# A change to a kernel

A Trainium2 kernel in Tile for eight cores. Each change is traced through the code before it is run; then its result is given, and at the end why.

## The inputs

From the reference program:

~~~python
kernel_name = 'mk_adj_resnorm_d4_adj_r2_ca4e2f'
~~~

The reference program's inputs, by name, type and shape, before any split over the cores:

~~~text
x: bfloat16 [1354, 256]
adj: bfloat16 [1354, 1354]
L0_gnn_weight: bfloat16 [256, 256]
L1_gnn_W_sa: bfloat16 [256, 256]
L1_gnn_a_sa: bfloat16 [1, 512]
L1_gnn_W_gcnb: bfloat16 [256, 256]
L1_gnn_b_gcnb: bfloat16 [256]
L1_gnn_Wa: bfloat16 [1, 512]
L1_gnn_ba: bfloat16 [1]
L1_gnn_Wb: bfloat16 [1, 512]
L1_gnn_bb: bfloat16 [1]
L2_gnn_W: bfloat16 [256, 256]
L2_gnn_b: bfloat16 [256]
L3_gnn_W_stack: bfloat16 [2, 256, 512]
~~~

## The kernel

This version passes the check below.

~~~python
import numpy as np
import concourse.bass as bass
from concourse import mybir
from concourse.masks import make_identity
A = mybir.AluOpType
F = mybir.ActivationFunctionType
BF = mybir.dt.bfloat16
F32 = mybir.dt.float32
X = mybir.AxisListType.X
ET = mybir.EngineType
NK = 11
PB = 42
KB = 112
L = 128 + PB
TAIL = 1242
BIG = 1e30
EPS = 1e-5
COL = [128 * k for k in range(8)] + [1024, 1136, TAIL]
KP = [128] * 8 + [KB] * 3
TILES = ((0, 128), (1, PB))
BANKS = ((0, 3), (3, 6), (6, 8), (8, 11))
def input_shard_spec():
    return {}
def kernel(tc, ins, outs):
    nc = tc.nc
    V, S, G, PE, SP = nc.vector, nc.scalar, nc.gpsimd, nc.tensor, nc.sync
    x, adj, out = ins["x"], ins["adj"], outs[0]
    pid = SP.partition_id()
    vtab = np.ones((8, PB, 1), np.float32)
    for c in range(8):
        for r in range(14):
            if 14 * c + r < 6:
                vtab[c, 28 + r, 0] = 0.0
    vt_dram = nc.inline_tensor(vtab, name="own_valid")
    from contextlib import ExitStack
    with ExitStack() as es:
        cst = es.enter_context(tc.sbuf_pool(name="cst", bufs=1))
        wk = es.enter_context(tc.sbuf_pool(name="wk", bufs=2))
        psd = es.enter_context(tc.psum_pool(name="psd", bufs=1))
        pss = es.enter_context(tc.psum_pool(name="pss", bufs=7))
        def ct(shape, dt, name):
            return cst.tile(shape, dt, name=name)
        def ps(bf=False):
            if bf:
                return pss.tile([128, 1024], BF, name="ps")
            return pss.tile([128, 512], F32, name="ps")
        XA, XB, XTA, XTB = {}, {}, {}, {}
        for n in (1, 2):
            XA[n] = ct([128, 2, 8, 128], BF, f"xga{n}")
        for n in (3, 4, 5):
            XA[n] = ct([128, 8, 256], BF, f"xga{n}")
        for n in (1, 2, 3, 4, 5):
            XB[n] = ct([KB, 3, 256], BF, f"xgb{n}")
        for n in (3, 4):
            XTA[n] = ct([128, 2, 8, 128], BF, f"xtga{n}")
            XTB[n] = ct([128, 2, 3, KB], BF, f"xtgb{n}")
        srgA = ct([128, 8, 2], F32, "srgA")
        srgB = ct([KB, 3, 2], F32, "srgB")
        cdA = ct([128, 8], F32, "cdA")
        cdB = ct([PB, 8], F32, "cdB")
        shared = [t[:] for d in (XA, XB, XTA, XTB) for t in d.values()] + [srgA[:], srgB[:], cdA[:], cdB[:]]
        cc = es.enter_context(tc.collective(replica_groups=[list(range(8))], shared_outs=shared, sems=24))
        es.enter_context(tc.manual_schedule(engines={ET.PE, ET.Activation, ET.DVE, ET.Pool, ET.SP}))
        sems = iter(cc.sems)
        def bcast(dst, src, pat, rearrange=False):
            s = next(sems)
            kw = {"rearrange": pat} if rearrange else {"repeat": pat}
            inc = cc.remote_dma_broadcast_einops(dst, src, remote_sem=s, sizes={"r": 14} if "r)" in pat else None, **kw)
            cc.wait_inc(s, inc, acquire=[dst])
        w0 = ct([128, 2, 256], BF, "w0")
        xa = ct([128, NK, 256], BF, "xa")
        ar = ct([128, 1354], BF, "ar")
        br = ct([PB, 1354], BF, "br")
        x0 = ct([128, 2, 256], BF, "x0")
        adjv = adj[1024:1248, :].rearrange("(k c r) n -> c k r n", c=8, r=14)
        adjt = adj[TAIL:1354, :].rearrange("(c r) n -> c r n", r=14)
        xv = x[1024:1248, :].rearrange("(k c r) n -> c k r n", c=8, r=14)
        xt = x[TAIL:1354, :].rearrange("(c r) n -> c r n", r=14)
        wsa = ct([128, 2, 256], BF, "wsa")
        abc = ct([128, 512], BF, "abc")
        S.preload_act_table_set("exp_and_others")
        S.dma_start(out=w0[:], in_=ins["L0_gnn_weight"].rearrange("(h p) f -> p h f", p=128))
        S.dma_start(out=xa[:, 0:4, :], in_=x[0:512, :].rearrange("(k p) f -> p k f", p=128))
        SP.dma_start(out=ar[:, 0:768], in_=adj[bass.ds(pid * 128, 128), 0:768])
        SP.dma_start(out=br[0:28, :], in_=adjv[bass.ds(pid, 1), :, :, :])
        SP.dma_start(out=br[28:42, :], in_=adjt[bass.ds(pid, 1), :, :])
        SP.dma_start(out=ar[:, 768:1354], in_=adj[bass.ds(pid * 128, 128), 768:1354])
        SP.dma_start(out=xa[:, 4:8, :], in_=x[512:1024, :].rearrange("(k p) f -> p k f", p=128))
        SP.dma_start(out=xa[0:KB, 8:10, :], in_=x[1024:1248, :].rearrange("(k p) f -> p k f", p=KB))
        SP.dma_start(out=xa[0:KB, 10, :], in_=x[TAIL:1354, :])
        SP.dma_start(out=wsa[:], in_=ins["L1_gnn_W_sa"].rearrange("(h p) f -> p h f", p=128))
        SP.dma_start(out=abc[:], in_=ins["L1_gnn_a_sa"][:, :].broadcast_to([128, 512]))
        SP.dma_start(out=x0[:, 0, :], in_=x[bass.ds(pid * 128, 128), :])
        SP.dma_start(out=x0[0:28, 1, :], in_=xv[bass.ds(pid, 1), :, :, :])
        SP.dma_start(out=x0[28:42, 1, :], in_=xt[bass.ds(pid, 1), :, :])
        ownv = ct([PB, 1], F32, "ownv")
        SP.dma_start(out=ownv[:], in_=vt_dram[bass.ds(pid, 1), :, :])
        zer = ct([128, 512], BF, "zer")
        V.memset(zer[:], 0.0)
        ident = ct([128, 128], BF, "ident")
        make_identity(nc, ident[:])
        adjT = ct([128, NK, L], BF, "adjT")
        V.memset(adjT[96:128, 8:11, :], 0.0)
        onesb = ct([128, 128], BF, "onesb")
        V.memset(onesb[:], 1.0)
        vones = ct([128, 128], BF, "vones")
        V.memset(vones[:], 1.0)
        V.memset(vones[0:6, :], 0.0)
        epsc = ct([128, 1], F32, "epsc")
        V.memset(epsc[:], EPS)
        mhalf = ct([128, 1], F32, "mhalf")
        V.memset(mhalf[:], -0.5)
        srs = ct([128, 2], F32, "srs")
        V.memset(srs[:, 0:1], 1.0)
        V.memset(srs[:, 1:2], -0.01)
        rcd = ct([128, 2], F32, "rcd")
        w3 = ct([128, 2, 2, 512], BF, "w3")
        SP.dma_start(out=w3[:], in_=ins["L3_gnn_W_stack"].rearrange("l (h p) f -> p l h f", p=128))
        wb = ct([128, 2, 258], BF, "wb")
        SP.dma_start(out=wb[:, :, 0:256], in_=ins["L1_gnn_W_gcnb"].rearrange("(h p) f -> p h f", p=128))
        wab = ct([128, 4, 2], BF, "wab")
        SP.dma_start(out=wab[:, :, 0:1], in_=ins["L1_gnn_Wa"].rearrange("o (q p) -> p q o", p=128))
        SP.dma_start(out=wab[:, :, 1:2], in_=ins["L1_gnn_Wb"].rearrange("o (q p) -> p q o", p=128))
        bias1 = ct([128, 258], BF, "bias1")
        G.memset(bias1[:], 0.0)
        SP.dma_start(out=bias1[0:1, 0:256], in_=ins["L1_gnn_b_gcnb"][:].unsqueeze(0))
        SP.dma_start(out=bias1[0:1, 256:257], in_=ins["L1_gnn_ba"][:].unsqueeze(0))
        SP.dma_start(out=bias1[0:1, 257:258], in_=ins["L1_gnn_bb"][:].unsqueeze(0))
        w2 = ct([128, 2, 256], BF, "w2")
        SP.dma_start(out=w2[:], in_=ins["L2_gnn_W"].rearrange("(h p) f -> p h f", p=128))
        b2 = ct([128, 256], BF, "b2")
        SP.dma_start(out=b2[:], in_=ins["L2_gnn_b"][:].unsqueeze(0).broadcast_to([128, 256]))
        onef = ct([1, 1], F32, "onef")
        V.memset(onef[:], 1.0)
        arm = ct([128, 1354], BF, "arm")
        brm = ct([PB, 1354], BF, "brm")
        bigm = ct([128, NK, L], BF, "bigm")
        maskT = ct([128, NK, L], BF, "maskT")
        dg = ct([128, 2, 128], BF, "dg")
        V.memset(dg[:, 1, 0:PB], 0.0)
        dummy = psd.tile([128, 512], F32, name="dummy")
        def fill(n, N=512):
            for _ in range(n):
                PE.matmul(dummy[:, 0:N], lhsT=zer[:, 0:128], rhs=zer[:, 0:N], start=True, stop=True, skip_group_check=True)
        fill(7)
        ba = ct([128, NK, 256], BF, "ba")
        V.tensor_scalar(out=ba[:, 0:4, :], in0=xa[:, 0:4, :], scalar1=0.0, scalar2=None, op0=A.is_gt)
        V.tensor_scalar(out=brm[:], in0=br[:], scalar1=0.0, scalar2=None, op0=A.not_equal)
        V.tensor_scalar(out=arm[:], in0=ar[:], scalar1=0.0, scalar2=None, op0=A.not_equal)
        sw = ct([128, 2, 256], BF, "sw")
        S.activation(sw[:], w0[:], F.Sign)
        bwT = ct([128, 2, 256], BF, "bwT")
        pt = ps(True)
        for h in range(2):
            for q in range(2):
                PE.transpose(pt[:, h * 256 + q * 128:h * 256 + q * 128 + 128], sw[:, q, h * 128:h * 128 + 128], ident[:])
        S.copy(bwT[:].rearrange("p h f -> p (h f)"), pt[:, 0:512])
        fill(2)
        for gi, (k0, k1) in enumerate(BANKS):
            pt = ps(True)
            Pk = KP[k0]
            for k in range(k0, k1):
                o = (k - k0) * L
                PE.transpose(pt[0:Pk, o:o + 128], ar[:, COL[k]:COL[k] + Pk], ident[:])
            for k in range(k0, k1):
                o = (k - k0) * L
                PE.transpose(pt[0:Pk, o + 128:o + L], br[:, COL[k]:COL[k] + Pk], ident[0:PB, 0:PB])
            dst = adjT[0:Pk, k0:k1, :].rearrange("p k i -> p (k i)")
            n = (k1 - k0) * L
            if gi % 2 == 0:
                V.tensor_copy(dst, pt[0:Pk, 0:n])
            else:
                S.copy(dst, pt[0:Pk, 0:n])
        V.memset(adjT[0:6, 10, :], 0.0)
        V.tensor_scalar(out=ba[:, 4:8, :], in0=xa[:, 4:8, :], scalar1=0.0, scalar2=None, op0=A.is_gt)
        V.tensor_scalar(out=ba[0:KB, 8:11, :], in0=xa[0:KB, 8:11, :], scalar1=0.0, scalar2=None, op0=A.is_gt)
        def aggmm(pt, h, k, lhs, mat):
            PE.matmul(pt[h][:, 0:L], lhsT=lhs, rhs=mat[0:KP[k], k, :],
                      start=(k == 0), stop=(k == NK - 1), skip_group_check=True)
        def pair():
            return ps(), ps()
        def evac2(pt, name):
            st = wk.tile([128, L], BF, name=name + "0"), wk.tile([128, L], BF, name=name + "1")
            V.tensor_copy(st[0][:], pt[0][:, 0:L])
            S.copy(st[1][:], pt[1][:, 0:L])
            return st
        def dense(st, t, w_of, n, extra=None):
            P = TILES[t][1]
            pt = ps()
            for h in range(2):
                PE.matmul(pt[0:P, 0:n], lhsT=st[h][:, 128 * t:128 * t + P], rhs=w_of(h),
                          start=(h == 0), stop=(h == 1 and extra is None), skip_group_check=True)
            if extra is not None:
                extra(pt, P, t)
            return pt
        def wt(shape, dt, name):
            return wk.tile(shape, dt, name=name)
        def ln_stats(y, t, P):
            st = wt([128, 6], F32, f"bst{t}")
            mv = wt([128, 2], F32, f"bmv{t}")
            V.bn_stats(st[0:P], y)
            return st, mv
        def ln_aggr(st, mv, t, P, pool):
            rs = wt([128, 1], F32, f"brs{t}")
            V.bn_aggr(mv[0:P], st[0:P])
            if pool:
                V.tensor_scalar(out=mv[0:P, 1:2], in0=mv[0:P, 1:2], scalar1=EPS, scalar2=None, op0=A.add)
                G.tensor_tensor(out=rs[0:P], in0=mv[0:P, 1:2], in1=mhalf[0:P], op=A.pow)
            else:
                S.activation(rs[0:P], mv[0:P, 1:2], F.Ln, bias=epsc[0:P])
                S.activation(rs[0:P], rs[0:P], F.Exp, scale=-0.5)
            return rs
        def ln_apply(y, mv, rs, P, dst):
            V.tensor_scalar(out=dst, in0=y, scalar1=mv[0:P, 0:1], scalar2=rs[0:P], op0=A.subtract, op1=A.mult)
        def tv(T, t, h):
            P = TILES[t][1]
            return T[:, 256 * t + h * P:256 * t + (h + 1) * P]
        def pe_T(xs, t):
            P = TILES[t][1]
            pt = ps(True)
            for h in range(2):
                PE.transpose(pt[:, h * P:h * P + P], xs[0:P, t, h * 128:h * 128 + 128], ident[0:P, 0:P])
            return pt
        M = ct([128, 2, 2, 256], BF, "M")
        def m_T(l):
            wT = wt([128, 4, 256], BF, "wT")
            for g in range(2):
                pt = ps(True)
                for q in range(2):
                    for h in range(2):
                        PE.transpose(pt[:, q * 256 + h * 128:q * 256 + h * 128 + 128],
                                     w3[:, l, h, (2 * g + q) * 128:(2 * g + q) * 128 + 128], ident[:])
                dst = wT[:, 2 * g:2 * g + 2, :].rearrange("p a b -> p (a b)")
                S.copy(dst, pt[:, 0:512])
            return wT
        def m_mm(l, wT):
            pt = ps()
            for h in range(2):
                for q in range(2):
                    PE.matmul(pt[:, h * 256:h * 256 + 256], lhsT=wT[:, q, h * 128:h * 128 + 128], rhs=wT[:, 2 + q, :],
                              start=(h == 0 and q == 0), stop=(q == 1), skip_group_check=True)
            S.copy(M[:, l].rearrange("p a b -> p (a b)"), pt[:])
        wlr = ct([128, 2, 2], F32, "wlr")
        junk = ct([128, 256], F32, "junk")
        wlb = ct([128, 2, 128], BF, "wlb")
        wrb = ct([128, 2, 128], BF, "wrb")
        p0 = pair()
        for k in range(NK):
            for h in range(2):
                aggmm(p0, h, k, ba[0:KP[k], k, h * 128:h * 128 + 128], adjT)
        def wvec(s):
            for h in range(2):
                V.tensor_tensor_reduce(out=junk[:], in0=wsa[:, h, :], in1=abc[:, s * 256:s * 256 + 256],
                                       op0=A.mult, op1=A.add, scale=1.0, scalar=0.0, accum_out=wlr[:, h, s:s + 1])
        wvec(1)
        for h in range(2):
            V.tensor_scalar(out=wrb[:, h, :], in0=ident[:], scalar1=wlr[:, h, 1:2], scalar2=None, op0=A.mult)
        ownvb = ct([PB, 1], BF, "ownvb")
        V.tensor_copy(ownvb[:], ownv[:])
        pwr = ps()
        for h in range(2):
            PE.matmul(pwr[:, h * 128:h * 128 + 128], lhsT=onesb[:], rhs=wrb[:, h, :], start=(h == 0), stop=True, skip_group_check=True)
        wrr = ct([128, 256], F32, "wrr")
        t0 = evac2(p0, "aggs")
        wvec(0)
        fill(1)
        po = [dense(t0, t, lambda h: bwT[:, h, :], 256) for t in range(2)]
        S.copy(wrr[:], pwr[:, 0:256])
        wT0 = m_T(0)
        fill(3)
        pC = ps()
        for k in range(NK):
            PE.matmul(pC[0:KP[k], k:k + 1], lhsT=arm[:, COL[k]:COL[k] + KP[k]], rhs=onesb[:, 0:1], start=(k == 0), stop=False, skip_group_check=True)
        for k in range(NK):
            PE.matmul(pC[0:KP[k], k:k + 1], lhsT=brm[:, COL[k]:COL[k] + KP[k]], rhs=ownvb[:], start=False, stop=True, skip_group_check=True)
        cds = ct([128, NK], F32, "cds")
        x1 = ct([128, 2, 256], BF, "x1")
        x1T = ct([128, 340], BF, "x1T")
        sro = ct([128, 2, 2], F32, "sro")
        srr = ct([128, 2], F32, "srr")
        y = [wt([128, 256], F32, f"y{t}") for t in range(2)]
        def y_l0(t, P):
            V.scalar_tensor_tensor(out=y[t][0:P], in0=po[t][0:P, 0:256], scalar=0.0, in1=x0[0:P, t, :], op0=A.max, op1=A.add)
        def sr(t, P):
            V.tensor_tensor_reduce(out=junk[0:P], in0=x1[0:P, t, :], in1=wrr[0:P], op0=A.mult, op1=A.add,
                                   scale=1.0, scalar=0.0, accum_out=srr[0:P, t:t + 1])
            V.tensor_scalar(out=sro[0:P, t, :], in0=srs[0:P], scalar1=srr[0:P, t:t + 1], scalar2=None, op0=A.mult)
        y_l0(0, 128)
        stA, mvA = ln_stats(y[0][:], 0, 128)
        rsA = ln_aggr(stA, mvA, 0, 128, True)
        y_l0(1, PB)
        ln_apply(y[0][:], mvA, rsA, 128, x1[:, 0, :])
        bcast(XA[1][:, 0], x1[:, 0, 0:128], "R p f -> S p R f")
        bcast(XA[1][:, 1], x1[:, 0, 128:256], "R p f -> S p R f")
        stB, mvB = ln_stats(y[1][0:PB], 1, PB)
        rsB = ln_aggr(stB, mvB, 1, PB, True)
        pt = pe_T(x1, 0)
        S.copy(x1T[:, 0:256], pt[:, 0:256])
        for h in range(2):
            V.tensor_scalar(out=wlb[:, h, :], in0=onesb[:], scalar1=wlr[:, h, 0:1], scalar2=None, op0=A.mult)
        ln_apply(y[1][0:PB], mvB, rsB, PB, x1[0:PB, 1, :])
        fill(2)
        pt = pe_T(x1, 1)
        S.copy(x1T[:, 256:340], pt[:, 0:84])
        sr(0, 128)
        bcast(srgA[:], sro[:, 0, :], "R p f -> S p R f")
        bcast(XB[1][:], x1[0:PB, 1, :], "R (k r) f -> S (R r) k f")
        V.tensor_scalar(out=bigm[:], in0=adjT[:], scalar1=0.0, scalar2=BIG, op0=A.is_equal, op1=A.mult)
        slb = ct([128, L], F32, "slb")
        psl = ps()
        for h in range(2):
            for t, P in TILES:
                PE.matmul(psl[:, 128 * t:128 * t + P], lhsT=wlb[:, h, :], rhs=tv(x1T, t, h), start=(h == 0 and t == 0), stop=(h == 1), skip_group_check=True)
        S.copy(slb[:], psl[:, 0:L])
        eg = ct([1, L], F32, "eg")
        fill(1)
        def x1k(k, h):
            return XA[1][:, h, k, :] if k < 8 else XB[1][:, k - 8, h * 128:h * 128 + 128]
        pT = pair()
        pU = pair()
        pR = ps()
        for h in range(2):
            for k in range(8):
                aggmm(pT, h, k, x1k(k, h), adjT)
        for h in range(2):
            for k in range(8, NK):
                aggmm(pT, h, k, x1k(k, h), adjT)
        eT = ct([128, NK, L], BF, "eT")
        def extra1(pt, P, t):
            for h in range(2):
                PE.matmul(pt[0:P, 256:258], lhsT=tv(x1T, t, h), rhs=wab[:, 2 + h, :], start=False, stop=False, skip_group_check=True)
            PE.matmul(pt[0:P, 0:258], lhsT=onesb[:, 0:P], rhs=bias1[:], start=False, stop=True, skip_group_check=True)
        for k in range(NK):
            K = KP[k]
            u = wk.tile([128, L], F32, name="u", bufs=4)
            sg = srgA[:, k, :] if k < 8 else srgB[:, k - 8, :]
            V.scalar_tensor_tensor(out=u[0:K], in0=slb[0:K], scalar=sg[:, 0:1], in1=bigm[0:K, k, :], op0=A.add, op1=A.max)
            S.activation(eT[0:K, k, :], u[0:K], F.Exp, bias=sg[:, 1:2], scale=-0.99)
            if k == 1:
                sr(1, PB)
                bcast(srgB[:], sro[0:PB, 1, :], "R (k r) f -> S (R r) k f")
            if k == 3:
                V.tensor_copy(cds[:, 0:8], pC[:, 0:8])
                V.tensor_copy(cds[0:KB, 8:11], pC[0:KB, 8:11])
                bcast(cdA[:], cds[:, 0:8], "R p S -> S p R", rearrange=True)
                bcast(cdB[:], cds[0:KB, 8:11], "R (S r) k -> S (k r) R", rearrange=True)
            PE.matmul(pR[:, 0:L], lhsT=onesb[0:K, :], rhs=eT[0:K, k, :], start=(k == 0), stop=(k == NK - 1), skip_group_check=True)
            for kk in ([k - 1] if k > 0 else []) + ([k] if k == NK - 1 else []):
                for h in range(2):
                    aggmm(pU, h, kk, x1k(kk, h), eT)
        V.tensor_copy(wb[:, :, 256:258], wab[:, 0:2, :])
        S.activation(eg[:], slb[0:1, :], F.Exp, scale=0.01)
        Ts = evac2(pT, "aggs")
        pBt = [dense(Ts, t, lambda h: wb[:, h, :], 258, extra1) for t in range(2)]
        V.tensor_scalar(out=maskT[:], in0=adjT[:], scalar1=0.0, scalar2=None, op0=A.not_equal)
        Rrow = ct([1, L], F32, "Rrow")
        V.scalar_tensor_tensor(out=Rrow[:], in0=eg[:], scalar=EPS, in1=pR[0:1, 0:L], op0=A.mult, op1=A.add)
        Us = evac2(pU, "aggs2")
        def row_to_cols(pt, row, c0):
            for t, P in TILES:
                PE.matmul(pt[0:P, c0 + t:c0 + t + 1], lhsT=row[0:1, 128 * t:128 * t + P], rhs=onef[:], start=(c0 == 0 and t == 0), stop=True, skip_group_check=True)
        pRc = ps()
        row_to_cols(pRc, Rrow, 0)
        pAt = [dense(Us, t, lambda h: wsa[:, h, :], 256) for t in range(2)]
        th, cab, zb, rr = {}, {}, {}, {}
        for t, P in TILES:
            th[t] = wt([128, 2], F32, f"th{t}")
            cab[t] = wt([128, 2], F32, f"cab{t}")
            zb[t] = wt([128, 256], F32, f"zb{t}")
            rr[t] = wt([128, 1], F32, f"rr{t}")
            S.activation(th[t][0:P], pBt[t][0:P, 256:258], F.Tanh, scale=0.5)
        for t, P in TILES:
            V.tensor_scalar(out=cab[t][0:P, 1:2], in0=th[t][0:P, 1:2], scalar1=1.0, scalar2=None, op0=A.add)
        for t, P in TILES:
            V.reciprocal(rr[t][0:P], pRc[0:P, t:t + 1])
        for t, P in TILES:
            V.scalar_tensor_tensor(out=cab[t][0:P, 0:1], in0=th[t][0:P, 0:1], scalar=1.0, in1=rr[t][0:P], op0=A.add, op1=A.mult)
            S.activation(zb[t][0:P], pBt[t][0:P, 0:256], F.Copy, scale=cab[t][0:P, 1:2])
        x2 = ct([128, 2, 256], BF, "x2")
        pDr = ps()
        for k in range(NK):
            PE.matmul(pDr[:, 0:L], lhsT=onesb[0:KP[k], :], rhs=maskT[0:KP[k], k, :], start=(k == 0), stop=(k == NK - 1), skip_group_check=True)
        Drow = ct([1, L], F32, "Drow")
        pD = ps()
        y = [wt([128, 256], F32, f"y{t}") for t in range(2)]
        tz = [wt([128, 256], F32, f"tz{t}") for t in range(2)]
        def z_l1(t, P):
            V.scalar_tensor_tensor(out=zb[t][0:P], in0=pAt[t][0:P, 0:256], scalar=cab[t][0:P, 0:1], in1=zb[t][0:P], op0=A.mult, op1=A.add)
            S.activation(tz[t][0:P], zb[t][0:P], F.Tanh, scale=0.25)
        def y_l1(t, P):
            V.scalar_tensor_tensor(out=y[t][0:P], in0=tz[t][0:P], scalar=0.5, in1=x1[0:P, t, :], op0=A.mult, op1=A.add)
        z_l1(0, 128)
        z_l1(1, PB)
        S.copy(Drow[:], pDr[0:1, 0:L])
        row_to_cols(pD, Drow, 0)
        wT1 = m_T(1)
        m_mm(0, wT0)
        fill(1)
        m_mm(1, wT1)
        S.preload_act_table_set("natural_log_exp_and_others")
        fill(2)
        y_l1(0, 128)
        stA, mvA = ln_stats(y[0][:], 0, 128)
        rsA = ln_aggr(stA, mvA, 0, 128, True)
        y_l1(1, PB)
        ln_apply(y[0][:], mvA, rsA, 128, x2[:, 0, :])
        for h in range(2):
            bcast(XA[2][:, h], x2[:, 0, h * 128:h * 128 + 128], "R p f -> S p R f")
        stB, mvB = ln_stats(y[1][0:PB], 1, PB)
        rsB = ln_aggr(stB, mvB, 1, PB, True)
        ln_apply(y[1][0:PB], mvB, rsB, PB, x2[0:PB, 1, :])
        bcast(XB[2][:], x2[0:PB, 1, :], "R (k r) f -> S (R r) k f")
        def x2k(k, h):
            return XA[2][:, h, k, :] if k < 8 else XB[2][:, k - 8, h * 128:h * 128 + 128]
        V.tensor_reduce(out=rcd[:, 0:1], in_=cdA[:], axis=X, op=A.add)
        V.tensor_reduce(out=rcd[0:PB, 1:2], in_=cdB[:], axis=X, op=A.add)
        V.reciprocal(rcd[:, 0:1], rcd[:, 0:1])
        V.reciprocal(rcd[0:PB, 1:2], rcd[0:PB, 1:2])
        base = ct([128, 2, 256], F32, "base")
        for t, P in TILES:
            dd = wt([128, 1], F32, f"dd{t}")
            V.tensor_tensor(out=dd[0:P], in0=rcd[0:P, t:t + 1], in1=pD[0:P, t:t + 1], op=A.mult)
            V.scalar_tensor_tensor(out=base[0:P, t, :], in0=b2[0:P], scalar=dd[0:P], in1=x2[0:P, t, :], op0=A.mult, op1=A.add)
        pY = pair()
        for h in range(2):
            for k in range(8):
                aggmm(pY, h, k, x2k(k, h), maskT)
        for h in range(2):
            for k in range(8, NK):
                aggmm(pY, h, k, x2k(k, h), maskT)
        Ys = evac2(pY, "aggs")
        po = [dense(Ys, t, lambda h: w2[:, h, :], 256) for t in range(2)]
        fill(7)
        x3 = ct([128, 2, 256], BF, "x3")
        x3T = ct([128, 340], BF, "x3T")
        y = [wt([128, 256], F32, f"y{t}") for t in range(2)]
        def y_l2(t, P):
            V.scalar_tensor_tensor(out=y[t][0:P], in0=po[t][0:P, 0:256], scalar=rcd[0:P, t:t + 1], in1=base[0:P, t, :], op0=A.mult, op1=A.add)
        def emit_T(n, xs, xT, t):
            pt = pe_T(xs, t)
            if t == 0:
                S.copy(xT[:, 0:128], pt[:, 0:128])
                bcast(XTA[n][:, 0], xT[:, 0:128], "R p i -> S p R i")
                S.copy(xT[:, 128:256], pt[:, 128:256])
                bcast(XTA[n][:, 1], xT[:, 128:256], "R p i -> S p R i")
            else:
                S.copy(xT[:, 256:340], pt[:, 0:84])
                bcast(XTB[n][:], xT[:, 256:340].rearrange("p (h i) -> p h i", h=2), "R p h (k r) -> S p h k (R r)")
        def emit_N(n, xs):
            bcast(XA[n][:], xs[:, 0, :], "R p f -> S p R f")
            bcast(XB[n][:], xs[0:PB, 1, :], "R (k r) f -> S (R r) k f")
        y_l2(0, 128)
        stA, mvA = ln_stats(y[0][:], 0, 128)
        rsA = ln_aggr(stA, mvA, 0, 128, False)
        y_l2(1, PB)
        ln_apply(y[0][:], mvA, rsA, 128, x3[:, 0, :])
        emit_T(3, x3, x3T, 0)
        stB, mvB = ln_stats(y[1][0:PB], 1, PB)
        rsB = ln_aggr(stB, mvB, 1, PB, False)
        ln_apply(y[1][0:PB], mvB, rsB, PB, x3[0:PB, 1, :])
        fill(2)
        emit_T(3, x3, x3T, 1)
        emit_N(3, x3)
        def gat(l, n, xs, xsT, between, emit):
            pq = pair()
            for g in range(2):
                for h in range(2):
                    for t, P in TILES:
                        PE.matmul(pq[g][:, 128 * t:128 * t + P], lhsT=M[:, l, h, g * 128:g * 128 + 128], rhs=tv(xsT, t, h),
                                  start=(h == 0 and t == 0), stop=(h == 1), skip_group_check=True)
            qT = evac2(pq, "qT")
            between()
            sc = [ps() for _ in range(4)]
            def score(k, h):
                b = next(i for i, (k0, k1) in enumerate(BANKS) if k0 <= k < k1)
                o = (k - BANKS[b][0]) * L
                lhs = XTA[n][:, h, k, :] if k < 8 else XTB[n][:, h, k - 8, :]
                PE.matmul(sc[b][0:KP[k], o:o + L], lhsT=lhs, rhs=qT[h][:],
                          start=(h == 0 and k == BANKS[b][0]), stop=False, skip_group_check=True)
            for h in range(2):
                for k in range(8):
                    score(k, h)
            for h in range(2):
                for k in range(8, NK):
                    score(k, h)
            c1 = wt([128, 3 * L], BF, "c1")
            mp = wt([128, L], BF, "mp")
            m2 = wt([128, L], BF, "m2")
            m3 = wt([128, L], BF, "m3")
            def rmax(dst, b, K):
                w = (BANKS[b][1] - BANKS[b][0]) * L
                V.tensor_reduce(out=dst[0:K], in_=sc[b][0:K, 0:w].rearrange("p (k i) -> p i k", i=L), axis=X, op=A.max)
            def tmax(o, a, b):
                V.tensor_tensor(out=o, in0=a, in1=b, op=A.max)
            rmax(mp, 0, 128)
            S.copy(c1[:], sc[1][:, 0:3 * L])
            rmax(m2, 2, 128)
            tmax(c1[:, 0:L], c1[:, 0:L], c1[:, L:2 * L])
            tmax(mp[:], mp[:], m2[:])
            tmax(c1[:, 0:L], c1[:, 0:L], c1[:, 2 * L:3 * L])
            rmax(m3, 3, KB)
            tmax(mp[:], mp[:], c1[:, 0:L])
            tmax(mp[0:KB], mp[0:KB], m3[0:KB])
            fill(5)
            mrow = wt([128, 2], F32, "mrow")
            pm = ps(True), ps(True)
            for t, P in TILES:
                PE.transpose(pm[t][0:P, 0:128], mp[:, 128 * t:128 * t + P], ident[:])
            fill(2)
            for t, P in TILES:
                V.tensor_reduce(out=mrow[0:P, t:t + 1], in_=pm[t][0:P, 0:128], axis=X, op=A.max)
            for t, P in TILES:
                V.tensor_scalar(out=dg[0:P, t, 0:P], in0=ident[0:P, 0:P], scalar1=mrow[0:P, t:t + 1], scalar2=-1.0, op0=A.mult, op1=A.mult)
            def madd(b):
                nk = BANKS[b][1] - BANKS[b][0]
                K = KP[BANKS[b][0]]
                for t, P in TILES:
                    PE.matmul(sc[b][0:K, 0:nk * L].rearrange("p (k i) -> p k i", i=L)[:, :, 128 * t:128 * t + P],
                              lhsT=onesb[:, 0:K], rhs=dg[:, t, 0:P].unsqueeze(1).broadcast_to([128, nk, P]),
                              start=False, stop=True, skip_group_check=True)
            for b in range(3):
                madd(b)
            ex = wt([128, NK, L], BF, "ex")
            am = wt([128, NK, L], BF, "am")
            pX = pair()
            pS = ps()
            Srow = wt([1, L], F32, "Srow")
            for b, (k0, k1) in enumerate(BANKS):
                K = KP[k0]
                S.activation(ex[0:K, k0:k1, :].rearrange("p k i -> p (k i)"), sc[b][0:K, 0:(k1 - k0) * L], F.Exp)
                V.tensor_tensor(out=am[0:K, k0:k1, :], in0=ex[0:K, k0:k1, :], in1=adjT[0:K, k0:k1, :], op=A.mult)
                for k in range(k0, k1):
                    vc = vones if k == 10 else onesb
                    PE.matmul(pS[:, 0:L], lhsT=vc[0:K, :], rhs=ex[0:K, k, :], start=(k == 0), stop=(k == NK - 1), skip_group_check=True)
                if b == 0:
                    madd(3)
                if b == 3:
                    V.tensor_copy(Srow[:], pS[0:1, 0:L])
                for k in range(k0, k1):
                    for h in range(2):
                        lhs = XA[n][:, k, h * 128:h * 128 + 128] if k < 8 else XB[n][:, k - 8, h * 128:h * 128 + 128]
                        PE.matmul(pX[h][:, 0:L], lhsT=lhs, rhs=am[0:K, k, :],
                                  start=(k == 0), stop=(k == NK - 1), skip_group_check=True)
            pSc = ps()
            row_to_cols(pSc, Srow, 0)
            aX = evac2(pX, "aggs")
            rS = wt([128, 2], F32, "rS")
            for t, P in TILES:
                V.reciprocal(rS[0:P, t:t + 1], pSc[0:P, t:t + 1])
            po = [dense(aX, t, lambda h: w3[:, l, h, 0:256], 256) for t in range(2)]
            z = [wt([128, 256], F32, f"z{t}") for t in range(2)]
            def mkz(t, P):
                V.scalar_tensor_tensor(out=z[t][0:P], in0=po[t][0:P, 0:256], scalar=rS[0:P, t:t + 1], in1=xs[0:P, t, :], op0=A.mult, op1=A.add)
            mkz.po, mkz.rS = po, rS
            emit(mkz, z)
        x4 = ct([128, 2, 256], BF, "x4")
        x4T = ct([128, 340], BF, "x4T")
        def leaky(dst, zz):
            V.scalar_tensor_tensor(out=dst, in0=zz, scalar=0.01, in1=zz, op0=A.mult, op1=A.max)
        def emit4(mkz, z):
            fill(2)
            mkz(0, 128)
            leaky(x4[:, 0, :], z[0][:])
            emit_T(4, x4, x4T, 0)
            mkz(1, PB)
            leaky(x4[0:PB, 1, :], z[1][0:PB])
            fill(2)
            emit_T(4, x4, x4T, 1)
            emit_N(4, x4)
        def between3():
            fill(2)
        gat(0, 3, x3, x3T, between3, emit4)
        x6 = ct([128, 2, 256], BF, "x6")
        def emit5(mkz, z):
            y = [wt([128, 256], F32, f"y{t}") for t in range(2)]
            poB, rSB = mkz.po[1], mkz.rS
            mkz(0, 128)
            S.activation(z[1][0:PB], poB[0:PB, 0:256], F.Copy, scale=rSB[0:PB, 1:2])
            G.tensor_tensor(out=z[1][0:PB], in0=z[1][0:PB], in1=x4[0:PB, 1, :], op=A.add)
            leaky(y[0][:], z[0][:])
            V.tensor_tensor(out=y[0][:], in0=y[0][:], in1=x3[:, 0, :], op=A.add)
            stA, mvA = ln_stats(y[0][:], 0, 128)
            rsA = ln_aggr(stA, mvA, 0, 128, False)
            leaky(y[1][0:PB], z[1][0:PB])
            G.tensor_tensor(out=y[1][0:PB], in0=y[1][0:PB], in1=x3[0:PB, 1, :], op=A.add)
            ln_apply(y[0][:], mvA, rsA, 128, x6[:, 0, :])
            for q in (0, 64):
                bcast(XA[5][q:q + 64], x6[q:q + 64, 0, :], "R p f -> S p R f")
            stB, mvB = ln_stats(y[1][0:PB], 1, PB)
            rsB = ln_aggr(stB, mvB, 1, PB, False)
            ln_apply(y[1][0:PB], mvB, rsB, PB, x6[0:PB, 1, :])
            bcast(XB[5][:], x6[0:PB, 1, :], "R (k r) f -> S (R r) k f")
        gat(1, 4, x4, x4T, lambda: fill(2), emit5)
        ov = out[0:1024, :].rearrange("(k p) f -> p k f", p=128)
        SP.dma_start(out=ov[0:64], in_=XA[5][0:64])
        S.dma_start(out=ov[64:128], in_=XA[5][64:128])
        SP.dma_start(out=out[1024:1248, :].rearrange("(k p) f -> p k f", p=KB), in_=XB[5][:, 0:2, :])
        S.dma_start(out=out[1248:1354, :], in_=XB[5][6:KB, 2, :])
~~~

## The check

Each version is built for the chip and then run in the instruction-level simulator with its race detector on. The run must end, and the outputs must be finite and agree with the reference within bounds. A version can fail by a data race, a semaphore race, a deadlock, NaN or inf, wrong values, a read of memory that it has not written, or a refusal by the build. The simulator fills memory that was never written with NaN and refuses most reads of bytes that still belong to an earlier tile. Tile gives a tile its slot at its first write; tiles of one tag take their slots in the order in which the code first writes them, while other ready work may be reordered; a deadlock over slots is found when the kernel is built. The race detector takes semaphore waits and drains, with what follows from them, as order. Queue order serves between TensorE's matmuls and transposes, except in the row-tile case below; on another engine it does not order a compute instruction's write after an earlier compute instruction's read, whatever the distance. It also counts as data races, when nothing orders them, two engines on one PSUM bank and 32-partition quadrant, reads included; two matmuls from different row tiles of one tiling mode into one bank and quadrant; and two Pool instructions in which different Q7 cores both read or both write the same 16 partitions, the cores being counted from each operand's start partition. A wait on an engine's compute instruction covers its earlier compute instructions. Most reads of SBUF or PSUM bytes last written under another tensor's name are refused, padding included.

## Change 1, to the kernel above

~~~diff
--- before.py
+++ after.py
@@ -59,7 +59,7 @@
         cdA = ct([128, 8], F32, "cdA")
         cdB = ct([PB, 8], F32, "cdB")
         shared = [t[:] for d in (XA, XB, XTA, XTB) for t in d.values()] + [srgA[:], srgB[:], cdA[:], cdB[:]]
-        cc = es.enter_context(tc.collective(replica_groups=[list(range(8))], shared_outs=shared, sems=24))
+        cc = es.enter_context(tc.collective(replica_groups=[list(range(8))], shared_outs=shared, sems=26))
         es.enter_context(tc.manual_schedule(engines={ET.PE, ET.Activation, ET.DVE, ET.Pool, ET.SP}))
         sems = iter(cc.sems)
         def bcast(dst, src, pat, rearrange=False):
@@ -130,8 +130,8 @@
         SP.dma_start(out=w2[:], in_=ins["L2_gnn_W"].rearrange("(h p) f -> p h f", p=128))
         b2 = ct([128, 256], BF, "b2")
         SP.dma_start(out=b2[:], in_=ins["L2_gnn_b"][:].unsqueeze(0).broadcast_to([128, 256]))
-        onef = ct([1, 1], F32, "onef")
-        V.memset(onef[:], 1.0)
+        c128 = ct([128, 1], F32, "c128")
+        V.memset(c128[:], 1.0 / 128)
         arm = ct([128, 1354], BF, "arm")
         brm = ct([PB, 1354], BF, "brm")
         bigm = ct([128, NK, L], BF, "bigm")
@@ -146,7 +146,6 @@
         ba = ct([128, NK, 256], BF, "ba")
         V.tensor_scalar(out=ba[:, 0:4, :], in0=xa[:, 0:4, :], scalar1=0.0, scalar2=None, op0=A.is_gt)
         V.tensor_scalar(out=brm[:], in0=br[:], scalar1=0.0, scalar2=None, op0=A.not_equal)
-        V.tensor_scalar(out=arm[:], in0=ar[:], scalar1=0.0, scalar2=None, op0=A.not_equal)
         sw = ct([128, 2, 256], BF, "sw")
         S.activation(sw[:], w0[:], F.Sign)
         bwT = ct([128, 2, 256], BF, "bwT")
@@ -155,7 +154,6 @@
             for q in range(2):
                 PE.transpose(pt[:, h * 256 + q * 128:h * 256 + q * 128 + 128], sw[:, q, h * 128:h * 128 + 128], ident[:])
         S.copy(bwT[:].rearrange("p h f -> p (h f)"), pt[:, 0:512])
-        fill(2)
         for gi, (k0, k1) in enumerate(BANKS):
             pt = ps(True)
             Pk = KP[k0]
@@ -169,11 +167,13 @@
             n = (k1 - k0) * L
             if gi % 2 == 0:
                 V.tensor_copy(dst, pt[0:Pk, 0:n])
+                if gi == 0:
+                    V.tensor_scalar(out=ba[:, 4:8, :], in0=xa[:, 4:8, :], scalar1=0.0, scalar2=None, op0=A.is_gt)
+                else:
+                    V.tensor_scalar(out=ba[0:KB, 8:11, :], in0=xa[0:KB, 8:11, :], scalar1=0.0, scalar2=None, op0=A.is_gt)
             else:
                 S.copy(dst, pt[0:Pk, 0:n])
         V.memset(adjT[0:6, 10, :], 0.0)
-        V.tensor_scalar(out=ba[:, 4:8, :], in0=xa[:, 4:8, :], scalar1=0.0, scalar2=None, op0=A.is_gt)
-        V.tensor_scalar(out=ba[0:KB, 8:11, :], in0=xa[0:KB, 8:11, :], scalar1=0.0, scalar2=None, op0=A.is_gt)
         def aggmm(pt, h, k, lhs, mat):
             PE.matmul(pt[h][:, 0:L], lhsT=lhs, rhs=mat[0:KP[k], k, :],
                       start=(k == 0), stop=(k == NK - 1), skip_group_check=True)
@@ -243,7 +243,7 @@
         wlr = ct([128, 2, 2], F32, "wlr")
         junk = ct([128, 256], F32, "junk")
         wlb = ct([128, 2, 128], BF, "wlb")
-        wrb = ct([128, 2, 128], BF, "wrb")
+        wrc = ct([128, 2, 1], BF, "wrc")
         p0 = pair()
         for k in range(NK):
             for h in range(2):
@@ -253,26 +253,16 @@
                 V.tensor_tensor_reduce(out=junk[:], in0=wsa[:, h, :], in1=abc[:, s * 256:s * 256 + 256],
                                        op0=A.mult, op1=A.add, scale=1.0, scalar=0.0, accum_out=wlr[:, h, s:s + 1])
         wvec(1)
-        for h in range(2):
-            V.tensor_scalar(out=wrb[:, h, :], in0=ident[:], scalar1=wlr[:, h, 1:2], scalar2=None, op0=A.mult)
+        wvec(0)
+        V.tensor_copy(wrc[:], wlr[:, :, 1:2])
+        t0 = evac2(p0, "aggs")
+        V.tensor_scalar(out=arm[:], in0=ar[:], scalar1=0.0, scalar2=None, op0=A.not_equal)
         ownvb = ct([PB, 1], BF, "ownvb")
         V.tensor_copy(ownvb[:], ownv[:])
-        pwr = ps()
-        for h in range(2):
-            PE.matmul(pwr[:, h * 128:h * 128 + 128], lhsT=onesb[:], rhs=wrb[:, h, :], start=(h == 0), stop=True, skip_group_check=True)
-        wrr = ct([128, 256], F32, "wrr")
-        t0 = evac2(p0, "aggs")
-        wvec(0)
         fill(1)
         po = [dense(t0, t, lambda h: bwT[:, h, :], 256) for t in range(2)]
-        S.copy(wrr[:], pwr[:, 0:256])
         wT0 = m_T(0)
         fill(3)
-        pC = ps()
-        for k in range(NK):
-            PE.matmul(pC[0:KP[k], k:k + 1], lhsT=arm[:, COL[k]:COL[k] + KP[k]], rhs=onesb[:, 0:1], start=(k == 0), stop=False, skip_group_check=True)
-        for k in range(NK):
-            PE.matmul(pC[0:KP[k], k:k + 1], lhsT=brm[:, COL[k]:COL[k] + KP[k]], rhs=ownvb[:], start=False, stop=True, skip_group_check=True)
         cds = ct([128, NK], F32, "cds")
         x1 = ct([128, 2, 256], BF, "x1")
         x1T = ct([128, 340], BF, "x1T")
@@ -281,44 +271,66 @@
         y = [wt([128, 256], F32, f"y{t}") for t in range(2)]
         def y_l0(t, P):
             V.scalar_tensor_tensor(out=y[t][0:P], in0=po[t][0:P, 0:256], scalar=0.0, in1=x0[0:P, t, :], op0=A.max, op1=A.add)
-        def sr(t, P):
-            V.tensor_tensor_reduce(out=junk[0:P], in0=x1[0:P, t, :], in1=wrr[0:P], op0=A.mult, op1=A.add,
-                                   scale=1.0, scalar=0.0, accum_out=srr[0:P, t:t + 1])
-            V.tensor_scalar(out=sro[0:P, t, :], in0=srs[0:P], scalar1=srr[0:P, t:t + 1], scalar2=None, op0=A.mult)
+        psr = {}
+        def sr_mm(t, P):
+            psr[t] = ps()
+            for h in range(2):
+                PE.matmul(psr[t][0:P, 0:1], lhsT=tv(x1T, t, h), rhs=wrc[:, h, :], start=(h == 0), stop=(h == 1), skip_group_check=True)
+        def sr_out(t, P):
+            V.tensor_scalar(out=sro[0:P, t, :], in0=srs[0:P], scalar1=psr[t][0:P, 0:1], scalar2=None, op0=A.mult)
+        def wl_b(h):
+            V.tensor_scalar(out=wlb[:, h, :], in0=onesb[:], scalar1=wlr[:, h, 0:1], scalar2=None, op0=A.mult)
+        psl = ps()
+        def sl_mm(t, P):
+            for h in range(2):
+                PE.matmul(psl[:, 128 * t:128 * t + P], lhsT=wlb[:, h, :], rhs=tv(x1T, t, h), start=(h == 0 and t == 0), stop=(h == 1), skip_group_check=True)
         y_l0(0, 128)
+        wl_b(0)
         stA, mvA = ln_stats(y[0][:], 0, 128)
+        wl_b(1)
         rsA = ln_aggr(stA, mvA, 0, 128, True)
         y_l0(1, PB)
         ln_apply(y[0][:], mvA, rsA, 128, x1[:, 0, :])
         bcast(XA[1][:, 0], x1[:, 0, 0:128], "R p f -> S p R f")
         bcast(XA[1][:, 1], x1[:, 0, 128:256], "R p f -> S p R f")
+        pt = pe_T(x1, 0)
+        S.copy(x1T[:, 0:256], pt[:, 0:256])
         stB, mvB = ln_stats(y[1][0:PB], 1, PB)
         rsB = ln_aggr(stB, mvB, 1, PB, True)
-        pt = pe_T(x1, 0)
-        S.copy(x1T[:, 0:256], pt[:, 0:256])
-        for h in range(2):
-            V.tensor_scalar(out=wlb[:, h, :], in0=onesb[:], scalar1=wlr[:, h, 0:1], scalar2=None, op0=A.mult)
+        pC = ps()
+        for k in range(NK):
+            PE.matmul(pC[0:KP[k], k:k + 1], lhsT=arm[:, COL[k]:COL[k] + KP[k]], rhs=onesb[:, 0:1], start=(k == 0), stop=False, skip_group_check=True)
+        sr_mm(0, 128)
+        sl_mm(0, 128)
+        sr_out(0, 128)
+        bcast(srgA[:], sro[:, 0, :], "R p f -> S p R f")
+        fill(1)
         ln_apply(y[1][0:PB], mvB, rsB, PB, x1[0:PB, 1, :])
-        fill(2)
         pt = pe_T(x1, 1)
         S.copy(x1T[:, 256:340], pt[:, 0:84])
-        sr(0, 128)
-        bcast(srgA[:], sro[:, 0, :], "R p f -> S p R f")
         bcast(XB[1][:], x1[0:PB, 1, :], "R (k r) f -> S (R r) k f")
         V.tensor_scalar(out=bigm[:], in0=adjT[:], scalar1=0.0, scalar2=BIG, op0=A.is_equal, op1=A.mult)
+        fill(1)
+        sl_mm(1, PB)
+        sr_mm(1, PB)
         slb = ct([128, L], F32, "slb")
-        psl = ps()
-        for h in range(2):
-            for t, P in TILES:
-                PE.matmul(psl[:, 128 * t:128 * t + P], lhsT=wlb[:, h, :], rhs=tv(x1T, t, h), start=(h == 0 and t == 0), stop=(h == 1), skip_group_check=True)
         S.copy(slb[:], psl[:, 0:L])
-        eg = ct([1, L], F32, "eg")
-        fill(1)
+        sr_out(1, PB)
+        bcast(srgB[:], sro[0:PB, 1, :], "R (k r) f -> S (R r) k f")
+        for k in range(NK):
+            PE.matmul(pC[0:KP[k], k:k + 1], lhsT=brm[:, COL[k]:COL[k] + KP[k]], rhs=ownvb[:], start=False, stop=True, skip_group_check=True)
+        V.tensor_copy(wb[:, :, 256:258], wab[:, 0:2, :])
+        eg = ct([128, L], F32, "eg")
         def x1k(k, h):
             return XA[1][:, h, k, :] if k < 8 else XB[1][:, k - 8, h * 128:h * 128 + 128]
         pT = pair()
         pU = pair()
         pR = ps()
+        pBt = [ps(), ps()]
+        for t, P in TILES:
+            PE.matmul(pBt[t][0:P, 0:258], lhsT=onesb[:, 0:P], rhs=bias1[:], start=True, stop=False, skip_group_check=True)
+            for h in range(2):
+                PE.matmul(pBt[t][0:P, 256:258], lhsT=tv(x1T, t, h), rhs=wab[:, 2 + h, :], start=False, stop=False, skip_group_check=True)
         for h in range(2):
             for k in range(8):
                 aggmm(pT, h, k, x1k(k, h), adjT)
@@ -326,19 +338,12 @@
             for k in range(8, NK):
                 aggmm(pT, h, k, x1k(k, h), adjT)
         eT = ct([128, NK, L], BF, "eT")
-        def extra1(pt, P, t):
-            for h in range(2):
-                PE.matmul(pt[0:P, 256:258], lhsT=tv(x1T, t, h), rhs=wab[:, 2 + h, :], start=False, stop=False, skip_group_check=True)
-            PE.matmul(pt[0:P, 0:258], lhsT=onesb[:, 0:P], rhs=bias1[:], start=False, stop=True, skip_group_check=True)
         for k in range(NK):
             K = KP[k]
             u = wk.tile([128, L], F32, name="u", bufs=4)
             sg = srgA[:, k, :] if k < 8 else srgB[:, k - 8, :]
             V.scalar_tensor_tensor(out=u[0:K], in0=slb[0:K], scalar=sg[:, 0:1], in1=bigm[0:K, k, :], op0=A.add, op1=A.max)
             S.activation(eT[0:K, k, :], u[0:K], F.Exp, bias=sg[:, 1:2], scale=-0.99)
-            if k == 1:
-                sr(1, PB)
-                bcast(srgB[:], sro[0:PB, 1, :], "R (k r) f -> S (R r) k f")
             if k == 3:
                 V.tensor_copy(cds[:, 0:8], pC[:, 0:8])
                 V.tensor_copy(cds[0:KB, 8:11], pC[0:KB, 8:11])
@@ -348,20 +353,26 @@
             for kk in ([k - 1] if k > 0 else []) + ([k] if k == NK - 1 else []):
                 for h in range(2):
                     aggmm(pU, h, kk, x1k(kk, h), eT)
-        V.tensor_copy(wb[:, :, 256:258], wab[:, 0:2, :])
-        S.activation(eg[:], slb[0:1, :], F.Exp, scale=0.01)
-        Ts = evac2(pT, "aggs")
-        pBt = [dense(Ts, t, lambda h: wb[:, h, :], 258, extra1) for t in range(2)]
+        Ts = wk.tile([128, L], BF, name="aggs0"), wk.tile([128, L], BF, name="aggs1")
+        for h in range(2):
+            V.tensor_copy(Ts[h][:], pT[h][:, 0:L])
+        S.activation(eg[:], slb[:], F.Exp, scale=0.01)
+        def pb_mm(t, P):
+            for h in range(2):
+                PE.matmul(pBt[t][0:P, 0:258], lhsT=Ts[h][:, 128 * t:128 * t + P], rhs=wb[:, h, :], start=False, stop=(h == 1), skip_group_check=True)
+        pb_mm(0, 128)
         V.tensor_scalar(out=maskT[:], in0=adjT[:], scalar1=0.0, scalar2=None, op0=A.not_equal)
-        Rrow = ct([1, L], F32, "Rrow")
-        V.scalar_tensor_tensor(out=Rrow[:], in0=eg[:], scalar=EPS, in1=pR[0:1, 0:L], op0=A.mult, op1=A.add)
+        Rrow = ct([128, L], F32, "Rrow")
+        V.scalar_tensor_tensor(out=Rrow[:], in0=eg[:], scalar=EPS, in1=pR[:, 0:L], op0=A.mult, op1=A.add)
         Us = evac2(pU, "aggs2")
-        def row_to_cols(pt, row, c0):
+        def row_to_cols(pt, row):
             for t, P in TILES:
-                PE.matmul(pt[0:P, c0 + t:c0 + t + 1], lhsT=row[0:1, 128 * t:128 * t + P], rhs=onef[:], start=(c0 == 0 and t == 0), stop=True, skip_group_check=True)
+                PE.matmul(pt[0:P, t:t + 1], lhsT=row[:, 128 * t:128 * t + P], rhs=c128[:], start=(t == 0), stop=True, skip_group_check=True)
         pRc = ps()
-        row_to_cols(pRc, Rrow, 0)
-        pAt = [dense(Us, t, lambda h: wsa[:, h, :], 256) for t in range(2)]
+        row_to_cols(pRc, Rrow)
+        pAt = [dense(Us, 0, lambda h: wsa[:, h, :], 256)]
+        pb_mm(1, PB)
+        pAt.append(dense(Us, 1, lambda h: wsa[:, h, :], 256))
         th, cab, zb, rr = {}, {}, {}, {}
         for t, P in TILES:
             th[t] = wt([128, 2], F32, f"th{t}")
@@ -370,17 +381,16 @@
             rr[t] = wt([128, 1], F32, f"rr{t}")
             S.activation(th[t][0:P], pBt[t][0:P, 256:258], F.Tanh, scale=0.5)
         for t, P in TILES:
-            V.tensor_scalar(out=cab[t][0:P, 1:2], in0=th[t][0:P, 1:2], scalar1=1.0, scalar2=None, op0=A.add)
-        for t, P in TILES:
             V.reciprocal(rr[t][0:P], pRc[0:P, t:t + 1])
         for t, P in TILES:
+            V.tensor_scalar(out=cab[t][0:P, 1:2], in0=th[t][0:P, 1:2], scalar1=1.0, scalar2=None, op0=A.add)
             V.scalar_tensor_tensor(out=cab[t][0:P, 0:1], in0=th[t][0:P, 0:1], scalar=1.0, in1=rr[t][0:P], op0=A.add, op1=A.mult)
             S.activation(zb[t][0:P], pBt[t][0:P, 0:256], F.Copy, scale=cab[t][0:P, 1:2])
         x2 = ct([128, 2, 256], BF, "x2")
         pDr = ps()
         for k in range(NK):
             PE.matmul(pDr[:, 0:L], lhsT=onesb[0:KP[k], :], rhs=maskT[0:KP[k], k, :], start=(k == 0), stop=(k == NK - 1), skip_group_check=True)
-        Drow = ct([1, L], F32, "Drow")
+        Drow = ct([128, L], F32, "Drow")
         pD = ps()
         y = [wt([128, 256], F32, f"y{t}") for t in range(2)]
         tz = [wt([128, 256], F32, f"tz{t}") for t in range(2)]
@@ -391,8 +401,8 @@
             V.scalar_tensor_tensor(out=y[t][0:P], in0=tz[t][0:P], scalar=0.5, in1=x1[0:P, t, :], op0=A.mult, op1=A.add)
         z_l1(0, 128)
         z_l1(1, PB)
-        S.copy(Drow[:], pDr[0:1, 0:L])
-        row_to_cols(pD, Drow, 0)
+        S.copy(Drow[:], pDr[:, 0:L])
+        row_to_cols(pD, Drow)
         wT1 = m_T(1)
         m_mm(0, wT0)
         fill(1)
@@ -449,6 +459,23 @@
         def emit_N(n, xs):
             bcast(XA[n][:], xs[:, 0, :], "R p f -> S p R f")
             bcast(XB[n][:], xs[0:PB, 1, :], "R (k r) f -> S (R r) k f")
+        qT = {n: [ct([128, L], BF, f"qT{n}{g}") for g in range(2)] for n in (3, 4)}
+        def q_A(l, n, xsT):
+            pq = pair()
+            for g in range(2):
+                for h in range(2):
+                    PE.matmul(pq[g][:, 0:128], lhsT=M[:, l, h, g * 128:g * 128 + 128], rhs=tv(xsT, 0, h), start=(h == 0), stop=(h == 1), skip_group_check=True)
+            return pq
+        def q_Aev(n, pq):
+            V.tensor_copy(qT[n][0][:, 0:128], pq[0][:, 0:128])
+            S.copy(qT[n][1][:, 0:128], pq[1][:, 0:128])
+        def q_B(l, n, xsT):
+            pq = pair()
+            for g in range(2):
+                for h in range(2):
+                    PE.matmul(pq[g][:, 0:PB], lhsT=M[:, l, h, g * 128:g * 128 + 128], rhs=tv(xsT, 1, h), start=(h == 0), stop=(h == 1), skip_group_check=True)
+            V.tensor_copy(qT[n][0][:, 128:L], pq[0][:, 0:PB])
+            S.copy(qT[n][1][:, 128:L], pq[1][:, 0:PB])
         y_l2(0, 128)
         stA, mvA = ln_stats(y[0][:], 0, 128)
         rsA = ln_aggr(stA, mvA, 0, 128, False)
@@ -457,25 +484,20 @@
         emit_T(3, x3, x3T, 0)
         stB, mvB = ln_stats(y[1][0:PB], 1, PB)
         rsB = ln_aggr(stB, mvB, 1, PB, False)
+        pq = q_A(0, 3, x3T)
         ln_apply(y[1][0:PB], mvB, rsB, PB, x3[0:PB, 1, :])
         fill(2)
+        q_Aev(3, pq)
         emit_T(3, x3, x3T, 1)
+        q_B(0, 3, x3T)
         emit_N(3, x3)
-        def gat(l, n, xs, xsT, between, emit):
-            pq = pair()
-            for g in range(2):
-                for h in range(2):
-                    for t, P in TILES:
-                        PE.matmul(pq[g][:, 128 * t:128 * t + P], lhsT=M[:, l, h, g * 128:g * 128 + 128], rhs=tv(xsT, t, h),
-                                  start=(h == 0 and t == 0), stop=(h == 1), skip_group_check=True)
-            qT = evac2(pq, "qT")
-            between()
+        def gat(l, n, xs, xsT, emit):
             sc = [ps() for _ in range(4)]
             def score(k, h):
                 b = next(i for i, (k0, k1) in enumerate(BANKS) if k0 <= k < k1)
                 o = (k - BANKS[b][0]) * L
                 lhs = XTA[n][:, h, k, :] if k < 8 else XTB[n][:, h, k - 8, :]
-                PE.matmul(sc[b][0:KP[k], o:o + L], lhsT=lhs, rhs=qT[h][:],
+                PE.matmul(sc[b][0:KP[k], o:o + L], lhsT=lhs, rhs=qT[n][h][:],
                           start=(h == 0 and k == BANKS[b][0]), stop=False, skip_group_check=True)
             for h in range(2):
                 for k in range(8):
@@ -524,25 +546,35 @@
             am = wt([128, NK, L], BF, "am")
             pX = pair()
             pS = ps()
-            Srow = wt([1, L], F32, "Srow")
-            for b, (k0, k1) in enumerate(BANKS):
+            Srow = wt([128, L], F32, "Srow")
+            def softmax(b):
+                k0, k1 = BANKS[b]
                 K = KP[k0]
                 S.activation(ex[0:K, k0:k1, :].rearrange("p k i -> p (k i)"), sc[b][0:K, 0:(k1 - k0) * L], F.Exp)
                 V.tensor_tensor(out=am[0:K, k0:k1, :], in0=ex[0:K, k0:k1, :], in1=adjT[0:K, k0:k1, :], op=A.mult)
-                for k in range(k0, k1):
+            def s_mm(b):
+                for k in range(*BANKS[b]):
                     vc = vones if k == 10 else onesb
-                    PE.matmul(pS[:, 0:L], lhsT=vc[0:K, :], rhs=ex[0:K, k, :], start=(k == 0), stop=(k == NK - 1), skip_group_check=True)
-                if b == 0:
-                    madd(3)
-                if b == 3:
-                    V.tensor_copy(Srow[:], pS[0:1, 0:L])
-                for k in range(k0, k1):
+                    PE.matmul(pS[:, 0:L], lhsT=vc[0:KP[k], :], rhs=ex[0:KP[k], k, :], start=(k == 0), stop=(k == NK - 1), skip_group_check=True)
+            def x_mm(b):
+                for k in range(*BANKS[b]):
                     for h in range(2):
                         lhs = XA[n][:, k, h * 128:h * 128 + 128] if k < 8 else XB[n][:, k - 8, h * 128:h * 128 + 128]
-                        PE.matmul(pX[h][:, 0:L], lhsT=lhs, rhs=am[0:K, k, :],
-                                  start=(k == 0), stop=(k == NK - 1), skip_group_check=True)
+                        PE.matmul(pX[h][:, 0:L], lhsT=lhs, rhs=am[0:KP[k], k, :], start=(k == 0), stop=(k == NK - 1), skip_group_check=True)
+            for b in range(4):
+                softmax(b)
+            s_mm(0)
+            madd(3)
+            x_mm(0)
+            s_mm(1)
+            x_mm(1)
+            s_mm(2)
+            s_mm(3)
+            x_mm(2)
+            V.tensor_copy(Srow[:], pS[:, 0:L])
+            x_mm(3)
             pSc = ps()
-            row_to_cols(pSc, Srow, 0)
+            row_to_cols(pSc, Srow)
             aX = evac2(pX, "aggs")
             rS = wt([128, 2], F32, "rS")
             for t, P in TILES:
@@ -564,12 +596,13 @@
             emit_T(4, x4, x4T, 0)
             mkz(1, PB)
             leaky(x4[0:PB, 1, :], z[1][0:PB])
-            fill(2)
+            pq = q_A(1, 4, x4T)
             emit_T(4, x4, x4T, 1)
+            q_Aev(4, pq)
+            q_B(1, 4, x4T)
+            fill(1)
             emit_N(4, x4)
-        def between3():
-            fill(2)
-        gat(0, 3, x3, x3T, between3, emit4)
+        gat(0, 3, x3, x3T, emit4)
         x6 = ct([128, 2, 256], BF, "x6")
         def emit5(mkz, z):
             y = [wt([128, 256], F32, f"y{t}") for t in range(2)]
@@ -584,15 +617,15 @@
             leaky(y[1][0:PB], z[1][0:PB])
             G.tensor_tensor(out=y[1][0:PB], in0=y[1][0:PB], in1=x3[0:PB, 1, :], op=A.add)
             ln_apply(y[0][:], mvA, rsA, 128, x6[:, 0, :])
-            for q in (0, 64):
-                bcast(XA[5][q:q + 64], x6[q:q + 64, 0, :], "R p f -> S p R f")
+            for q in (0, 32, 64, 96):
+                bcast(XA[5][q:q + 32], x6[q:q + 32, 0, :], "R p f -> S p R f")
             stB, mvB = ln_stats(y[1][0:PB], 1, PB)
             rsB = ln_aggr(stB, mvB, 1, PB, False)
             ln_apply(y[1][0:PB], mvB, rsB, PB, x6[0:PB, 1, :])
             bcast(XB[5][:], x6[0:PB, 1, :], "R (k r) f -> S (R r) k f")
-        gat(1, 4, x4, x4T, lambda: fill(2), emit5)
+        gat(1, 4, x4, x4T, emit5)
         ov = out[0:1024, :].rearrange("(k p) f -> p k f", p=128)
-        SP.dma_start(out=ov[0:64], in_=XA[5][0:64])
-        S.dma_start(out=ov[64:128], in_=XA[5][64:128])
+        for q in (0, 32, 64, 96):
+            (S if q % 64 else SP).dma_start(out=ov[q:q + 32], in_=XA[5][q:q + 32])
         SP.dma_start(out=out[1024:1248, :].rearrange("(k p) f -> p k f", p=KB), in_=XB[5][:, 0:2, :])
         S.dma_start(out=out[1248:1354, :], in_=XB[5][6:KB, 2, :])
~~~

### Trace

1. The diff in order.
- `sems=24` becomes 26.
- `onef` [1,1] becomes `c128` [128,1] holding 1/128.
- The `arm` compare and the two later `ba` compares move, and a `fill(2)` goes.
- `wrb`/`pwr`/`wrr` go; `wrc` [128,2,1] BF comes, and `wvec(0)` moves up.
- `sr` becomes `sr_mm`/`sr_out` through PSUM `psr`; `psl` is split into `sl_mm`; `pC` is built in two separated parts; the `srgB` broadcast moves ahead of the loop.
- `pBt` takes its bias first and `pb_mm` later; `Ts` is copied by `V` alone.
- `eg`, `Rrow`, `Drow`, `Srow` grow to 128 rows.
- `qT` becomes constant tiles, filled by `q_A`/`q_Aev`/`q_B`.
- The `gat` bank loop becomes `softmax`, `s_mm`, `x_mm`, `madd(3)` in a new order.
- The `XA[5]` broadcast and the output stores go in four pieces of 32 partitions.

2. Do 26 semaphores suffice? The `bcast` calls: layer 0/1 has `XA[1]` twice, `srgA`, `XB[1]`, `srgB`, `cdA`, `cdB` = 7; `XA[2]` twice and `XB[2]` = 10; n=3 adds 3+2 = 15; n=4 makes 20; `XA[5]` four times and `XB[5]` = 25. One is left over.

3. Is `c128` right? `row_to_cols` contracts 128 rows of `row` with 1/128, so all rows must be equal and written. `pR` and `pDr` use `onesb[0:K, :]` with 128 output columns; `pS` uses `onesb` or `vones`, whose columns are all alike; `psl` uses `wlb`, whose columns are alike, so `slb` and `eg` have equal rows. The first matmul starts the bank with 128 partitions; t=1 writes column 1 with its bits clear and overwrites. The values come out unchanged.

4. Who writes `wrc`? `wvec(1)` and `wvec(0)` fill `wlr`, then `V.tensor_copy(wrc[:], wlr[:, :, 1:2])`. `sr_mm(0)` gives `x1T` transposed times the right vector into `psr[0][0:128, 0:1]`; `sr_mm(1)` writes 42 rows. `sr_out` reads it as an fp32 pointer scalar in PSUM, which the Trainium skill's PSUM page allows, since pointer scalars do not count against VectorE's single PSUM tensor input. It closes there.

5. Accumulation flags. `psl`: (t=0, h=0) starts over four quadrants; t=1 uses columns 128:170, clear, so it overwrites and then adds. `pC`: only k=0 starts; the `brm` half adds later in the same columns, other tiles lying in other banks. `pBt`: bias starts columns 0:258, `wab` adds in 256:258, and `pb_mm` adds to all of them with `stop` at h=1. Nothing clears an open sum.

6. Do seven `ps` slots last through layer 1? Before the loop `pC`, `pBt` (2) and `pT` (2) are live: 5. At k=0 `pR` makes 6; at k=1, kk=0, `pU[0]` makes 7 and `pU[1]` would be the eighth. Its first write needs `pC` released. The reads of `pC` are the `cds` copies at k=3 on `V`; before them `V` needs only `slb`, `srgA`, `bigm` and four `u` slots, none of which waits on `pU`. PE stalls and `V` moves on, so there is no cycle. Afterwards 7 are live, and the `Ts` copies release `pT` before `pRc`.

7. Is `qT` complete before `score`? `q_A` makes columns 0:128 from tile 0 of `xsT`, and `q_B` makes 42 columns, copied to `128:L`. Both g are covered, so all 170 columns are written for n=3 and n=4. `x4T[:, 0:256]` is written by `emit_T(4, x4, x4T, 0)` before `q_A(1, 4, x4T)`. Sound.

8. The moved `ba` compares: gi=0 handles 4:8, gi=2 handles 8:11 on `KB` rows; both precede the `p0` matmuls. `arm` is now written after `t0` but ahead of `pC`. Fine.

9. The output pieces: q = 0, 64 go through `SP` and 32, 96 through `S`, each with its own broadcast and wait. All 128 partitions are covered.

10. The `gat` order. Ahead of it, unchanged, stands `for b in range(3): madd(b)`, so banks 0 to 2 have the row maximum subtracted. The old loop ran `madd(3)` inside its b=0 trip, before the exponential of b=3. The new code runs `for b in range(4): softmax(b)`, then `s_mm(0)`, then `madd(3)`. Does `softmax(3)` still see the subtraction? It issues `S.activation(ex[0:K, 8:11, :]..., sc[3][0:112, 0:510], F.Exp)` when the latest writes traced to `sc[3]` are the `score` matmuls. Tile takes dependencies from trace order, so the later `madd(3)` becomes a write that waits for this read. That is ordered, so no race and no cycle; but ex for k=8..10 is exp(score), while k=0..7 is exp(score − max).

11. Consequence, b=0 against b=3 for one destination i: terms of 0..7 are scaled by exp(−max_i) and terms of 8..10 by 1. `pS` and `pX` add both, and `rS` divides by the mixed sum. The ratio is wrong by exp(max_i), so the 330 tail sources are overweighted wherever max_i is positive. Nothing else writes `sc[3]`, and both `gat` calls do this on every core.

12. Slots in `gat`: four `sc`, `pS`, two `pX` are exactly 7, and `pm` has been released by its `mrow` reads. `sc[3]` stays held until `madd(3)`, ahead of `pX`. No deadlock hides the fault.

13. Finite or not? exp overflows only above about 88. Rows of `x3` are normalised (norm about 16); weights of ordinary size give scores in the tens, which fp32 and bf16 carry. Overflow to inf is possible, since the weight scale is not printed, but less likely.

14. Weighing: the missing subtraction in bank 3 is certain on every schedule; the build and race conditions checked above close. The forecast is finite but wrong attention in both layers, with inf as the second possibility.

Verdict before the run: it gives wrong values (chance of passing: 4 in 100).

### Result

The version produced NaN or inf.

~~~text
concourse.bass_interp.WorkerFailure: Worker process crashed during simulation: 1 (exit code 1), 2 (exit code 1), 3 (exit code 1), 4 (exit code 1), 6 (exit code 1), 7 (exit code 1), 8 (exit code 1)
Worker 1 raised bass_rust.NonfiniteError: dt.float32@ps_756_set:[[512, 112], [1, 510]]_acted has 938 nonfinite elements, 1.6421568627450982%
(The other workers' errors are in this exception's `raised`, and on stderr.)
~~~

## Trying a fix

Step 10 already found this fault. The pattern `[[512, 112], [1, 510]]` is `sc[3][0:112, 0:510]`, the input of `softmax(3)`: unshifted scores exceed the exponential's fp32 range in 938 of its 57120 elements, so step 13's less likely outcome occurred. `madd(3)` must precede `softmax(3)`.

~~~diff
--- before.py
+++ after.py
@@ -562,8 +562,9 @@
                         lhs = XA[n][:, k, h * 128:h * 128 + 128] if k < 8 else XB[n][:, k - 8, h * 128:h * 128 + 128]
                         PE.matmul(pX[h][:, 0:L], lhsT=lhs, rhs=am[0:KP[k], k, :], start=(k == 0), stop=(k == NK - 1), skip_group_check=True)
-            for b in range(4):
+            for b in range(3):
                 softmax(b)
             s_mm(0)
             madd(3)
+            softmax(3)
             x_mm(0)
             s_mm(1)
~~~

With `madd(3)` traced first, the exponential of bank 3 waits for the subtraction, and all eleven blocks share one shift. TensorE keeps its order; `s_mm(3)` and `x_mm(3)` still follow `softmax(3)`. No tile is added: `pS` starts beside at most four `sc` tiles, and `pX` brings the count to at most 7. The remaining risk is a race or value fault elsewhere in the large change that the early crash hid, though the other steps of its rewrite recount cleanly. Chance of passing: 88 in 100.

The patched version passed the check.

The run confirms that the build, the simulation, the race detector and the value check pass; the patched version was not run on a chip. The patch cures the fault. In it `softmax(3)` waits for `madd(3)`, which stands behind `s_mm(0)` in the TensorE queue. Extending `for b in range(3): madd(b)` to bank 3 would be another place. No run tested the other hunks alone, so none is proven singly.

## Why change 1 failed

The deciding rule is code arithmetic: every bank needs the same row maximum subtracted before `F.Exp`. It comes from the shared sums in `pS` and `pX`. Before the change, `madd(3)` in the `b == 0` trip protected bank 3, three trips ahead of its exponential. The message does not name which `gat` call; both have the fault.

On a chip (not run) this would do harm: finite `ex` for k = 8 to 10 would be scaled differently from k = 0 to 7 inside one sum. Infinite `ex` would meet zeros of `adjT` and `vones`, which gives NaN. No ordering rule of the checker is involved.

The trace in hindsight. Steps 10 and 11 reached the cause; step 13 chose the wrong symptom, and step 14 carried it into the forecast. Step 13 said "weights of ordinary size give scores in the tens" without any printed weight scale. The same step put the norm of a normalised row at about 16. Two such rows give a product of up to 256 before the matrix `M` acts, so a score above 88 could not be ruled out. It also looked only at `x3`, while the second `gat` call takes `x4`, which `leaky` writes without any normalisation.

The margin was also judged for a typical score, whereas the stop is met by a single overflowing element among all those of bank 3. The subtraction in the passing kernel guards against exactly this, and its absence should have put overflow ahead of wrong finite values. The exact size of the scores still depended on input weights that are not printed. Step 11's scaling error is real but comes second: the run stops when the exponential makes a nonfinite value.

To carry over. When a softmax loop is split and reordered, check for each bank that the maximum's subtraction is issued before that bank's exponential. If one is missed, ask first whether the largest raw score can exceed about 88, since one overflow stops the run before any comparison.
